# A change to a kernel

A Trainium2 kernel in raw Bass. Each change is traced through the code before it is run; then its result is given, and at the end why.

## The inputs

The reference program's inputs, by name, type and shape:

~~~text
L0_attn_hidden_states: float32 [8, 512, 128]
L0_attn_norm_w: float32 [128]
L0_attn_in_proj_w: float32 [128, 5152]
L0_attn_conv_w: float32 [3072, 4]
L0_attn_conv_b: float32 [3072]
L0_attn_dt_bias: float32 [32]
L0_attn_A_log: float32 [32]
L0_attn_D: float32 [32]
L0_attn_gate_norm_w: float32 [2048]
L0_attn_out_proj_w: float32 [2048, 128]
L0_ffn_ln1_g: float32 [128]
L0_ffn_ln1_b: float32 [128]
L0_ffn_w1: float32 [512, 128]
L0_ffn_b1: float32 [512]
L0_ffn_ln2_g: float32 [512]
L0_ffn_ln2_b: float32 [512]
L0_ffn_w2: float32 [128, 512]
L0_ffn_b2: float32 [128]
~~~

## The kernel

This version passes the check below. Parts that the changes do not touch are left out, as marked.

~~~python
from contextlib import ExitStack
import concourse.bass as bass
from concourse import mybir
F32 = mybir.dt.float32
F32R = mybir.dt.float32r
BF16 = mybir.dt.bfloat16
ALU = mybir.AluOpType
ACT = mybir.ActivationFunctionType
AX_X = mybir.AxisListType.X
P = 128
NB, S, DM = 8, 512, 128
H, HP, G, NS, KW = 32, 64, 8, 64, 4
DI = H * HP
CH = S // P
NCH = NB * CH
UNITS, R = G // 2, 4
SLOTS = UNITS * R
TILES = 10
CONVS = 6
HID = 512
HT = HID // P
EPS = 1e-5
MAGIC = 1.5 * 2.0 ** 23
Z0, X0, B0, C0, DT0 = 0, DI, 2 * DI, 2 * DI + G * NS, 2 * DI + 2 * G * NS
DPROJ = DT0 + H
PLAN = [[2, 3], [0, 1], [4], [5]]
CONV_ORDER = [(q, t) for q in range(UNITS) for r in range(R) for t in PLAN[r]]
NCONV = len(CONV_ORDER)
def tap_numbers():
    found, n = {}, 0
    for q in range(UNITS):
        for r in range(R):
            for shift in range(1, KW):
                for t in PLAN[r]:
                    found[q, t, shift] = n
                    n += 1
    return found
TAP = tap_numbers()
NTAP = len(TAP)
LAG_SSD, LAG_M, LAG_STATE, LAG_Y, LAG_SUM, LAG_VAR, LAG_FACTOR, LAG_NORM, LAG_OUT = 4, 5, 6, 7, 8, 12, 13, 14, 15
QUANT_SLOT = 7
XN_SLOT = 8
XO_SLOT = LAG_OUT
def back(b, n, lag):
    m = n - lag
    while m < 0:
        b, m = b - 1, m + SLOTS
    if isinstance(b, int) and not 0 <= b < NB:
        return None
    return b, m
def following(b):
    return None if isinstance(b, int) and b + 1 >= NB else b + 1
# ... lines 53 to 70 left out
MISC = misc_plan()
PROJ = [(4 * q + r, t) for q in range(UNITS) for r in range(R) for t in PLAN[r] + ["z"]]
assert len(PROJ) % 2 == 0
def proj_position(n, t):
    return PROJ.index((n, t))
assert len(MISC) % 2 == 0
def build(nc, hid_in, norm_w, in_w, conv_w, conv_b, dt_bias, a_log, d_skip, gnorm_w, out_w,
          ln1_g, ln1_b, w1, b1, ln2_g, ln2_b, w2, b2, out):
    ctx = ExitStack()
    with ctx:
        def sb(name, shape, dt=F32):
            return ctx.enter_context(nc.sbuf_tensor(name, shape, dt))
        def pb(name, shape, dt=F32):
            return ctx.enter_context(nc.psum_tensor(name, shape, dt))
        def sem(name):
            return ctx.enter_context(nc.semaphore(name))
# ... lines 87 to 117 left out
        xn_dram = nc.dram_tensor("xn_scratch", (P, NCH, DM), F32, kind="Internal").ap()
        res_dram = nc.dram_tensor("residual_scratch", (P, NCH, DM), F32, kind="Internal").ap()
        x1_dram = nc.dram_tensor("x1_scratch", (P, NCH, DM), F32, kind="Internal").ap()
# ... lines 121 to 124 left out
        conv = sb("conv", [P, 4, S])
# ... lines 126 to 128 left out
        cbs = sb("cbs", [P, 2, S])
# ... lines 130 to 136 left out
        gated = sb("gated", [P, 2, R, S])
# ... lines 138 to 144 left out
        def xn_of(ring, b):
            return ring[:, bass.ds(b % 2, 1), :].rearrange("p a s -> p (a s)")
        def chan_of(q, t):
            return 0 if t == 0 else 1 + (CONVS - 1) * (q % 2) + t - 1
        bank = [pb(f"bank{i}", [P, S]) for i in range(8)]
# ... lines 150 to 154 left out
        gflat = gated[:, :, :, :].rearrange("p a b s -> p (a b s)")
# ... lines 156 to 202 left out
        x1_stored = sem("x1_stored")
# ... lines 204 to 236 left out
        out_copied = sem("out_copied")
        xo_ready = sem("xo_ready")
        x1_done = sem("x1_done")
        pr_scan = sem("pr_scan")
        dt_aux = sem("dt_aux")
        out_step = sem("out_step")
        f_loaded = [sem("f_loaded_even"), sem("f_loaded_odd")]
        f_xstats = sem("f_xstats")
        f_xaggr = sem("f_xaggr")
        f_xeps = sem("f_xeps")
        f_xr = sem("f_xr")
        f_xn = sem("f_xn")
        f_xb = sem("f_xb")
        f_t = sem("f_t")
        f_tcopy = sem("f_tcopy")
        f_mm1 = sem("f_mm1")
        f_h = sem("f_h")
        f_gelu = sem("f_gelu")
        f_hstats = sem("f_hstats")
        f_haggr = sem("f_haggr")
        f_heps = sem("f_heps")
        f_hr = sem("f_hr")
        f_nrm = sem("f_nrm")
        f_nt = sem("f_nt")
        f_ntcopy = sem("f_ntcopy")
        f_mm2 = sem("f_mm2")
        f_out = sem("f_out")
        f_stored = [sem("f_stored_even"), sem("f_stored_odd")]
        b_load = sem("b_load")
        q_load = sem("q_load")
        q_ones = sem("q_ones")
        q_abs = sem("q_abs")
        q_tot = sem("q_tot")
        q_step = sem("q_step")
        q_t = sem("q_t")
        q_copied = sem("q_copied")
        def after(eng, s, per, b, i):
            if isinstance(b, int) and b * per + i + 1 <= 0:
                return
            eng.wait_ge(s, b * per + (i + 1))
        def raw_t(i):
            return work[:, 1024 * i:1024 * i + 1024].rearrange("p (c d) -> p c d", d=DM)
        qw, qt = conv[:, 0:2, :], conv[:, 2:4, :]
        ones = xn_stage[:, 0, :]
        qs = xn_stage[:, 1, :]
        fx = gated[:, 0, 0:2, :].rearrange("p a (c d) -> p a c d", d=DM)
        fxb = gated[:, 0, 2:4, :].rearrange("p a (c d) -> p a c d", d=DM)
        fo = gated[:, 1, 0:2, :].rearrange("p a (c d) -> p a c d", d=DM)
        fxn = xdt[:, 0, :].rearrange("p (c d) -> p c d", d=DM)
        fxt = xdt[:, 1, :]
        bias1 = xdt[:, 2, :]
        bias2 = xdt[:, 3, 0:DM]
        fh = gate[:, :, :]
        fge = lm[:, :, :, :].rearrange("p (k a) b s -> p k (a b) s", k=2)
        fnt = cdec[:, :, :]
        fst = sq[:, :]
        bn_x = fst[:, 0:6 * CH].rearrange("p (c k) -> p c k", k=6)
        mv_x = fst[:, 32:32 + 2 * CH].rearrange("p (c k) -> p c k", k=2)
        ve_x, r_x = fst[:, 48:48 + CH], fst[:, 64:64 + CH]
        bn_h = fst[:, 128:128 + 6 * CH].rearrange("p (c k) -> p c k", k=6)
        mv_h = fst[:, 160:160 + 2 * CH].rearrange("p (c k) -> p c k", k=2)
        ve_h, r_h = fst[:, 176:176 + CH], fst[:, 192:192 + CH]
        h_bank = (bank[1], bank[2], bank[6], bank[7])
        def ffn_steps(step, loop):
            for i in range(-1, 2):
                step(i, i % 2, i // 2)
            with loop(1, NB // 2 - 1) as k:
                step(k * 2, 0, k)
                step(k * 2 + 1, 1, k)
            for i in range(NB - 2, NB + 2):
                step(i, i % 2, i // 2)
        def there(i, shift):
            return not isinstance(i, int) or 0 <= i + shift < NB
        def reach(eng, s, value, per, more=0):
            if isinstance(value, int) and value * per + more <= 0:
                return
            eng.wait_ge(s, value * per + more)
        def tile_sources(q):
            found = []
            bsrc = raw_w2[:, P * q:P * q + P]
            csrc = raw_w2[:, G * NS + P * q:G * NS + P * q + P]
            found.append((0, (bsrc, lambda w: w[:, q, 0, :])))
            found.append((1, (csrc, lambda w: w[:, q, 1, :])))
            for t0, at in ((2, X0), (CONVS, Z0)):
                src = raw_w[:, at + 512 * q:at + 512 * q + 512].rearrange("p (a r d) -> p r a d", a=2, r=R)
                found.append((t0, (src, lambda w, t0=t0: w[:, q, t0:t0 + R, :].rearrange("p r (a d) -> p r a d", a=2))))
            return found
        NSMALL = 3 + 2 * UNITS * 4 + 4 + 4
        def misc_position(kind, n, k=0):
            return [j for j, x in enumerate(MISC) if x[0] == n and x[1] == kind][k]
        def misc_of(kind, n, k=0):
            return misc_bank[misc_position(kind, n, k) % 2][:, :]
        block = ctx.enter_context(nc.Block())
        @block.sync
        def _(sp):
# ... lines 332 to 336 left out
            with nc.allow_non_contiguous_dma(reason="small parameters"):
                sp.dma_start(nw[:, :], norm_w.rearrange("(p o) -> p o", o=1)).then_inc(small_loaded, 16)
                sp.dma_start(dtb[:, :], dt_bias.rearrange("(o h) -> o h", o=1).broadcast_to([P, H])).then_inc(small_loaded, 16)
                sp.dma_start(alog[:, :], a_log.rearrange("(o h) -> o h", o=1).broadcast_to([P, H])).then_inc(small_loaded, 16)
                for a in range(2):
                    half = slice(HP * a, HP * a + HP)
                    for q in range(UNITS):
# ... lines 344 to 349 left out
                        sp.dma_start(dskip[half, R * q:R * q + R],
                                     d_skip.rearrange("(q a r) -> q a r", q=UNITS, a=2)[q, a:a + 1].broadcast_to([HP, R])).then_inc(small_loaded, 16)
                for t, at in ((0, DI), (1, DI + G * NS)):
                    sp.dma_start(cw[:, :, t, :], conv_w[at:at + G * NS].rearrange("(q p) k -> p q k", p=P)).then_inc(small_loaded, 16)
# ... lines 354 to 360 left out
                for q in range(UNITS):
                    sp.dma_start(w_out[HP * a:HP * a + HP, R * q:R * q + R, :], src[:, q]).then_inc(wo_loaded, 16)
            for i in range(4):
                sp.wait_ge(resid, i + 1)
                sp.dma_start(res_dram[:, 8 * i:8 * i + 8, :], xg[i]).then_inc(res_stored, 16)
                sp.wait_ge(xn_done, i + 1)
                sp.dma_start(xn_dram[:, 8 * i:8 * i + 8, :], xc[i]).then_inc(xn_stored, 16)
            sp.wait_ge(res_stored, 64)
            sp.wait_ge(xn_stored, 64)
            def batch(b):
                if following(b) is not None:
                    sp.wait_ge(xnt_ready, b + 1)
                    sp.dma_start(xn_stage[:, :, :], xn_dram[:, bass.ds((b + 1) * CH, CH), :]).then_inc(staged, 16)
                if not (isinstance(b, int) and b == 0):
                    sp.wait_ge(x1_done, b)
                    sp.dma_start(x1_dram[:, bass.ds((b - 1) * CH, CH), :], r_stage[:, :, :]).then_inc(x1_stored, 16)
                    sp.wait_ge(x1_stored, b * 16)
                if not (isinstance(b, int) and b == NB):
                    sp.dma_start(r_stage[:, :, :], res_dram[:, bass.ds(b * CH, CH), :]).then_inc(res_loaded, 16)
            batch(0)
            with sp.Fori(1, NB - 1) as b:
                batch(b)
            batch(NB - 1)
            sp.wait_ge(silu_done, NB * NCONV)
            sp.dma_start(qw[:, 0, :].rearrange("p (t d) -> p t d", d=DM), w1.rearrange("(t p) d -> p t d", p=P)).then_inc(q_load, 16)
            sp.dma_start(qw[:, 1, :], w2).then_inc(q_load, 16)
            batch(NB)
            sp.dma_start(bias1[:, :], b1.rearrange("(o h) -> o h", o=1).broadcast_to([P, HID])).then_inc(b_load, 16)
            sp.dma_start(bias2[:, :], b2.rearrange("(o h) -> o h", o=1).broadcast_to([P, DM])).then_inc(b_load, 16)
            out_v = out.rearrange("b (c p) d -> b p c d", p=P)
            def store(j, par):
                sp.wait_ge(f_out, j + 1)
                sp.dma_start(out_v[bass.ds(j, 1)].rearrange("b p c d -> p (b c) d"), fo[:, par, :, :]).then_inc(f_stored[par], 16)
            def step(i, par, k):
                if there(i, 1):
                    reach(sp, f_xn, i, CH)
                    reach(sp, f_xb, i, 1)
                    sp.dma_start(fx[:, 1 - par, :, :], x1_dram[:, bass.ds((i + 1) * CH, CH), :]).then_inc(f_loaded[1 - par], 16)
                if there(i, -2):
                    store(i - 2, par)
            ffn_steps(step, sp.Fori)
            for par in range(2):
                sp.wait_ge(f_stored[par], 16 * (NB // 2))
        @block.gpsimd
        def _(gp):
            gp.memset(ident4[:, :], 0.0).then_inc(consts, 1)
            gp.memset(ident_b[:, :], 0.0).then_inc(consts, 1)
            gp.memset(sel[:, :, :], 0.0).then_inc(consts, 1)
            gp.memset(neghalf[:, :], -0.5).then_inc(consts, 1)
            gp.memset(inv_dm[:, :], 1.0 / DM).then_inc(consts, 1)
            gp.memset(eps_c[:, :], EPS).then_inc(consts, 1)
            gp.memset(one_c[:, :], 1.0).then_inc(consts, 1)
            gp.memset(zeros, 0.0).then_inc(consts, 1)
            gp.memset(blockones[:, :], 0.0).then_inc(consts, 1)
            gp.memset(hbd[:, :, :, :], 0.0).then_inc(consts, 1)
            gp.wait_ge(consts, 10)
            gp.affine_select(out=ident_b[:, :], in_=ident_b[:, :], compare_op=ALU.not_equal, fill=1.0, base=0,
                             pattern=[[-1, P]], channel_multiplier=1).then_inc(consts, 1)
            i4 = ident4[:, :].rearrange("p (c i) -> p c i", c=CH)
            gp.affine_select(out=i4, in_=i4, compare_op=ALU.not_equal, fill=1.0, base=0,
                             pattern=[[0, CH], [-1, P]], channel_multiplier=1).then_inc(consts, 1)
            for k in range(3):
                gp.wait_ge(consts, 12 + UNITS * k)
                part = sel[32 * k:32 * k + 32, :, :]
                part = part.rearrange("k (q r) (a c) -> k q r a c", r=R, a=2)
                for q in range(UNITS):
                    gp.affine_select(out=part[:, q], in_=part[:, q], compare_op=ALU.not_equal, fill=1.0, base=-8 * q,
                                     pattern=[[-1, R], [-4, 2], [0, P]], channel_multiplier=1).then_inc(consts, 1)
            for a in range(2):
                gp.wait_ge(consts, 12 + 3 * UNITS + a)
                gp.memset(blockones[HP * a:HP * a + HP, a:a + 1], 1.0).then_inc(consts, 1)
            gp.wait_ge(consts, 26)
            def rsqrt_chain(s, n0, vsum, r1, r2, rr, width):
                inv, eps, exponent = inv_dm[:, 0:width], eps_c[:, 0:width], neghalf[:, 0:width]
                gp.tensor_tensor(r2, vsum, inv, ALU.mult).then_inc(s, 1)
                gp.wait_ge(s, n0 + 1)
                gp.tensor_tensor(r1, r2, eps, ALU.add).then_inc(s, 1)
                gp.wait_ge(s, n0 + 2)
                gp.tensor_tensor(r1, r1, exponent, ALU.pow).then_inc(s, 1)
# ... lines 440 to 443 left out
                gp.wait_ge(s, n0 + 5)
                gp.tensor_tensor(r2, r2, eps, ALU.add).then_inc(s, 1)
                gp.wait_ge(s, n0 + 6)
                gp.tensor_tensor(r2, r2, exponent, ALU.pow).then_inc(s, 1)
# ... lines 448 to 454 left out
            for i in range(4):
                gp.wait_ge(t_done, i + 1)
                gp.tensor_tensor(xg[i], xg[i], raw_t(i), ALU.add).then_inc(resid, 1)
            gp.wait_ge(pr_split, 5)
            gp.wait_ge(xnlo, NB)
            def slot(b, n):
                q, r = divmod(n, R)
                if back(b, n, LAG_NORM) is not None:
                    bb, m = back(b, n, LAG_NORM)
                    v = m // R
                    after(gp, rbc_copied, UNITS, bb, v)
                    after(gp, sq_done, SLOTS, bb, m)
                    gp.tensor_tensor(gated[:, v % 2, m % R, :], gated[:, v % 2, m % R, :], rbs[:, :], ALU.mult).then_inc(normed, 1)
                ssd = back(b, n, LAG_M)
                if ssd is not None:
                    bb, m = ssd
                    mq, mr = divmod(m, R)
                    after(gp, xdt_done, SLOTS, bb, m)
                    after(gp, scanned, 2 * SLOTS, bb, 2 * m + 1)
                    after(gp, s_ready, SLOTS, bb, m - 2)
                    for a in range(2):
                        ldec = (lm[:, mr, a, :].rearrange("p (c i) -> p c i", c=CH)[:, 0:CH - 1, P - 1:P]
                                .broadcast_to([P, CH - 1, HP]))
                        gp.tensor_tensor(xw[:, mr % 2, :, HP * a:HP * a + HP],
                                         xdt[:, mr, :].rearrange("p (c d) -> p c d", c=CH)[:, 0:CH - 1, HP * a:HP * a + HP],
                                         ldec, ALU.mult).then_inc(xw_done, 1)
                    after(gp, cb_copied, 2 * UNITS, bb, 2 * mq + 1)
                    after(gp, xw_done, 2 * SLOTS, bb, 2 * m + 1)
                    gp.tensor_tensor(lm[:, mr, :, :], lm[:, mr, :, :], cbs[:, :, :], ALU.mult).then_inc(m_done, 1)
                yy = back(b, n, LAG_SUM)
                if yy is not None and yy[1] % R > 0:
                    bb, m = yy
                    after(gp, sq_done, SLOTS, bb, m)
                    after(gp, ssum_step, 3 * UNITS, bb, 3 * (m // R) + m % R - 2)
                    gp.tensor_tensor(ssum[:, m // R % 2, :], ssum[:, m // R % 2, :], sq[:, :], ALU.add).then_inc(ssum_step, 1)
                if r == 0 and back(b, n, LAG_VAR) is not None:
                    bb, m = back(b, n, LAG_VAR)
                    v = m // R
                    after(gp, var_copied, UNITS, bb, v)
                    after(gp, rexp_done, UNITS, bb, v - 1)
                    gp.tensor_tensor(rtok[:, :], vtok[:, :], neghalf[:, 0:2 * CH], ALU.pow).then_inc(rstd_done, 1)
            for n in range(SLOTS):
                slot(0, n)
            with gp.Fori(1, NB - 1) as b:
                for n in range(SLOTS):
                    slot(b, n)
            for b in (NB - 1, NB):
                for n in range(SLOTS):
                    slot(b, n)
            gp.wait_ge(xo_ready, NB)
            gp.wait_ge(b_load, 32)
            def step(i, par, k):
                if there(i, 1):
                    reach(gp, f_xaggr, i, CH, 2 * CH)
                    gp.tensor_tensor(ve_x, mv_x[:, :, 1], eps_c[:, 0:CH], ALU.add).then_inc(f_xeps, 1)
                    reach(gp, f_xeps, i, 1, 2)
                    reach(gp, f_xn, i, CH, CH)
                    gp.tensor_tensor(r_x, ve_x, neghalf[:, 0:CH], ALU.pow).then_inc(f_xr, 1)
                if there(i, -1):
                    reach(gp, f_haggr, i, CH)
                    gp.tensor_tensor(ve_h, mv_h[:, :, 1], eps_c[:, 0:CH], ALU.add).then_inc(f_heps, 1)
                    reach(gp, f_heps, i, 1)
                    reach(gp, f_nrm, i, CH, -CH)
                    gp.tensor_tensor(r_h, ve_h, neghalf[:, 0:CH], ALU.pow).then_inc(f_hr, 1)
                if there(i, 0):
                    reach(gp, f_loaded[par], k, 16, 16)
                    reach(gp, f_out, i, 1, -1)
                    gp.tensor_tensor(fxb[:, par, :, :], fx[:, par, :, :],
                                     bias2[:, :].unsqueeze(1).broadcast_to([P, CH, DM]), ALU.add).then_inc(f_xb, 1)
            ffn_steps(step, gp.Fori)
        @block.scalar
        def _(act):
            for i in range(4):
                act.wait_ge(cent, i + 1)
                act.activation(raw_t(i), xc[i], ACT.Square).then_inc(sqd, 1)
            act.wait_ge(w_norm, 1)
            act.activation(wdt_hi[:, :], raw_w2[:, DT0 - 4096:DT0 - 4096 + H], ACT.Copy).then_inc(w_split_dt, 1)
            act.wait_ge(w_norm, 2)
            for q in range(UNITS):
                for t0, src in tile_sources(q):
                    act.activation(src[1](w_hi), src[0], ACT.Copy).then_inc(whi, 1)
            for b in range(NB):
                act.wait_ge(xn_t, b + 1)
                if b >= 2:
                    act.wait_ge(dt_mm, b - 1)
                act.activation(xn_hi[:, b % 2, :], bank[b % 2][:, :], ACT.Copy).then_inc(xnhi, 1)
            act.wait_ge(dtstep_v, 2)
            act.activation(aexp[:, :, :], aexp[:, :, :], ACT.Exp).then_inc(dtstep_a, 1)
            act.wait_ge(dtstep_v, 4)
            act.activation(wk[1], wk[1], ACT.Exp, scale=-1.0).then_inc(dtstep_a, 1)
            act.wait_ge(dtstep_v, 20)
            act.activation(wk[4], wk[4], ACT.Exp, scale=-1.0).then_inc(dtstep_a, 1)
            for i in range(NB):
                act.wait_ge(da_t, i + 1)
                act.activation(da_parts[:, S * i:S * i + S], bank[i % 2][0:96, 0:S // 2].bitcast(BF16), ACT.Copy).then_inc(da_copied, 1)
            act.wait_ge(wo_loaded, 16 * 2 * UNITS)
            act.wait_ge(small_loaded, NSMALL * 16)
# ... lines 552 to 555 left out
            act.wait_ge(xnt_ready, 1)
            act.activation(xn_hi[:, 0, :], bank[6][:, :], ACT.Copy).then_inc(hi_done, 1)
            def slot(b, n):
                q, r = divmod(n, R)
                real = not (isinstance(b, int) and b == NB)
                if real:
                    for t in PLAN[r]:
                        ci = CONV_ORDER.index((q, t))
                        after(act, proj_ready, NCONV, b, ci)
                        after(act, silu_done, NCONV, b, ci - 4)
                        act.activation(conv[:, ci % 4, :], proj_bank[proj_position(n, t) % 2][:, :], ACT.Identity,
                                       scale=cw[:, q, t, KW - 1:KW], bias=cb_bias[:, q, t:t + 1]).then_inc(acc_init, 1)
                prev = back(b, n, 1)
                if prev is not None:
                    bb, m = prev
                    pq, prr = divmod(m, R)
                    for t in PLAN[prr]:
                        i = CONV_ORDER.index((pq, t))
                        after(act, tap, NTAP, bb, TAP[pq, t, KW - 1])
                        if t == 0:
                            after(act, bt_ready, UNITS, bb, pq - 1)
                            after(act, cb_ready, 2 * UNITS, bb, 2 * (pq - 1) + 1)
                        elif t == 1:
                            after(act, cdec_done, SLOTS, bb, 4 * (pq - 2) + 3)
                        else:
                            after(act, skipped, SLOTS, bb, 4 * (pq - 2) + t - 2)
                        act.activation(chan[:, chan_of(pq, t), :], conv[:, i % 4, :], ACT.Silu).then_inc(silu_done, 1)
                st = back(b, n, LAG_STATE + 1)
                if st is not None:
# ... lines 585 to 591 left out
                if yy is not None:
# ... lines 593 to 599 left out
                    else:
                        after(act, ssum_step, 3 * UNITS, bb, 3 * v + m % R - 2)
                        dst = sq[:, :]
                    act.activation(dst, gated[:, v % 2, m % R, :], ACT.Square).then_inc(sq_done, 1)
                if r == 1 and back(b, n, LAG_FACTOR) is not None:
                    bb, m = back(b, n, LAG_FACTOR)
                    v = m // R
                    after(act, rstd_done, UNITS, bb, v)
                    after(act, rbc_ready, UNITS, bb, v - 1)
                    act.activation(rexp[:, :, :], rtok[:, :].unsqueeze(2).broadcast_to([P, 2 * CH, HP]), ACT.Copy).then_inc(rexp_done, 1)
                ssd = back(b, n, LAG_SSD)
                if n == XN_SLOT and following(b) is not None:
# ... lines 612 to 625 left out
                if r == 1 and back(b, n, LAG_M) is not None:
# ... lines 627 to 631 left out
                    for a in range(2):
                        after(act, cb_ready, 2 * UNITS, bb, 2 * v + a)
                        after(act, m_done, SLOTS, bb, m - 1)
                        act.activation(cbs[:, a, :], misc_of("cb", n, a), ACT.Copy).then_inc(cb_copied, 1)
                if ssd is not None:
                    bb, m = ssd
# ... lines 638 to 658 left out
            for k in range(2):
                act.wait_ge(q_t, k + 1)
                act.activation((w1t, w2t)[k][:, :], bank[k][:, :], ACT.Copy).then_inc(q_copied, 1)
            def step(i, par, k):
                if there(i, 0):
                    for c in range(CH):
                        reach(act, f_h, i, CH, c + 1)
                        reach(act, f_nt, i, HT, -HT)
                        act.activation(fge[:, par, c, :], fh[:, c, :], ACT.Gelu).then_inc(f_gelu, 1)
                if there(i, 1):
                    reach(act, f_t, i, 1, 2)
                    reach(act, f_mm1, i, CH, CH)
                    act.activation(fxt, bank[0][:, :], ACT.Identity, scale=fg1[:, :], bias=fb1[:, :]).then_inc(f_tcopy, 1)
                if there(i, -1):
                    for t in range(HT):
                        reach(act, f_nt, i, HT, t + 1 - HT)
                        reach(act, f_mm2, i, 1, -1)
                        act.activation(fnt[:, t, :], bank[3 + t % 2][:, :], ACT.Identity, scale=fg2[:, t:t + 1],
                                       bias=fb2[:, t:t + 1]).then_inc(f_ntcopy, 1)
# ... lines 678 to 680 left out
        def _(dve):
            V = nc.vector
            dve.wait_ge(x_loaded, 64)
            for i in range(4):
                V.tensor_reduce(stat[:, 8 * i:8 * i + 8], xg[i], AX_X, ALU.add).then_inc(mean_sum, 1)
            dve.wait_ge(mean_sum, 4)
            V.tensor_scalar(stat[:, 32:64], stat[:, 0:32], 1.0 / DM, None, ALU.mult).then_inc(mean_sum, 1)
            dve.wait_ge(mean_sum, 5)
            for i in range(4):
# ... lines 690 to 692 left out
            for i in range(4):
                dve.wait_ge(sqd, i + 1)
                V.tensor_reduce(stat[:, 64 + 8 * i:72 + 8 * i], raw_t(i), AX_X, ALU.add).then_inc(sq_sum, 1)
            dve.wait_ge(w_loaded, 32)
            dve.wait_ge(small_loaded, NSMALL * 16)
# ... lines 698 to 721 left out
            def chain(ins):
                nonlocal step
                step += 1
                ins.then_inc(dtstep_v, 1)
                dve.wait_ge(dtstep_v, step)
# ... lines 727 to 735 left out
            for k in range(2):
                V.tensor_tensor(raw3[:, 16 * k:16 * k + 16, :], bank[2 + k][:, :].rearrange("p (c h) -> p c h", h=H),
                                dtb[:, :].unsqueeze(1).broadcast_to([P, 16, H]), ALU.add).then_inc(dt_raw, 1)
            dve.wait_ge(dt_raw, 2)
            chain(V.tensor_scalar(wk[1], wk[0], -1.0, None, ALU.mult))
# ... lines 741 to 755 left out
            w4 = wk[4].rearrange("p (c h) -> p c h", h=H)
            V.tensor_tensor(w4, dt_all[:, :, :], aexp[:, 0:1, :].broadcast_to([P, NCH, H]), ALU.mult).then_inc(dt_aux, 1)
            dve.wait_ge(dt_aux, 2)
            V.tensor_scalar(wk[4], wk[4], 200.0, None, ALU.min).then_inc(dt_aux, 1)
# ... lines 760 to 769 left out
            for i in range(NB):
                dve.wait_ge(pr_t, i + 1)
                for c in range(CH):
                    at = S * i + P * c
                    V.tensor_tensor_scan(prod[:, at:at + P], bank[2 + i % 2][0:H, P * c:P * c + P], zeros[:, :], 1.0,
                                         ALU.mult, ALU.add).then_inc(pr_scan, 1)
            dve.wait_ge(pr_scan, NCH)
            res = work[0:H, 0:4096]
            V.tensor_copy(pr_parts[0:H, :], prod).then_inc(pr_split, 1)
# ... lines 779 to 788 left out
            dve.wait_ge(hi_done, 1)
            V.tensor_tensor(xn_lo[:, 0, :], bank[6][:, :], xn_hi[:, 0, :].bitcast(F32), ALU.subtract).then_inc(lo_done, 1)
            def slot(b, n):
                q, r = divmod(n, R)
                real = not (isinstance(b, int) and b == NB)
                ssd = back(b, n, LAG_SSD)
                if ssd is not None:
# ... lines 796 to 798 left out
                    for a in range(2):
                        after(dve, bc_ready, 3 * SLOTS, bb, 3 * m + a)
                        V.tensor_tensor_scan(lm[:, mr, a, :], bc_bank[(3 * m + a) % 2][:, :], ident4[:, :], 0.0,
                                             ALU.mult, ALU.add).then_inc(scanned, 1)
                if ssd is not None:
                    bb, m = ssd
# ... lines 805 to 811 left out
                if real:
                    for shift in range(1, KW):
                        for t in PLAN[r]:
# ... lines 815 to 819 left out
                            V.scalar_tensor_tensor(out=conv[:, ci % 4, shift:S], in0=proj_bank[i % 2][:, 0:S - shift],
                                                   scalar=cw[:, q, t, KW - 1 - shift:KW - shift],
                                                   in1=conv[:, ci % 4, shift:S], op0=ALU.mult, op1=ALU.add).then_inc(tap, 1)
                st = back(b, n, LAG_STATE)
                if st is not None:
# ... lines 825 to 830 left out
                    for c in range(1, CH - 1):
                        after(dve, hstep, 3 * SLOTS, bb, 3 * m + c - 1)
                        V.scalar_tensor_tensor(out=hpk[:, m % 2, c, :], in0=hpk[:, m % 2, c - 1, :],
                                               scalar=pend[:, m % R, c:c + 1], in1=sbank[:, NS * c:NS * c + NS],
                                               op0=ALU.mult, op1=ALU.add).then_inc(hstep, 1)
                if ssd is not None:
                    bb, m = ssd
                    mr = m % R
                    after(dve, bc_ready, 3 * SLOTS, bb, 3 * m + 2)
                    pbank = bc_bank[(3 * m + 2) % 2]
                    V.tensor_copy(pend[:, mr, :].unsqueeze(2),
                                  pbank[:, :].rearrange("p (c i) -> p c i", c=CH)[:, :, P - 1:P]).then_inc(pend_done, 1)
                    V.tensor_tensor(cdec[:, mr, :], pbank[:, :], chan[:, chan_of(mq, 1), :], ALU.mult).then_inc(cdec_done, 1)
                yy = back(b, n, LAG_Y)
                if yy is not None:
# ... lines 846 to 848 left out
                    after(dve, out_step, SLOTS, bb, m - 8)
                    V.scalar_tensor_tensor(out=gated[:, v % 2, mr, :], in0=chan[:, chan_of(v, 2 + mr), :],
                                           scalar=dskip[:, m:m + 1], in1=y_bank[:, :],
                                           op0=ALU.mult, op1=ALU.add).then_inc(skipped, 1)
                    after(dve, gate_done, SLOTS, bb, m)
                    after(dve, skipped, SLOTS, bb, m)
                    V.tensor_tensor(gated[:, v % 2, mr, :], gated[:, v % 2, mr, :], gate[:, mr, :],
                                    ALU.mult).then_inc(gated_done, 1)
                if n == XN_SLOT and following(b) is not None:
                    after(dve, hi_done, 1, b, 1)
                    V.tensor_tensor(xn_of(xn_lo, following(b)), misc_of("xn", n), xn_of(xn_hi, following(b)).bitcast(F32),
                                    ALU.subtract).then_inc(lo_done, 1)
                if n == XO_SLOT and back(b, n, SLOTS) is not None:
                    bb, _ = back(b, n, SLOTS)
                    after(dve, xo_ready, 1, bb, 0)
                    dve.wait_ge(res_loaded, bb * 16 + 16)
                    xs = r_stage[:, :, :]
                    V.tensor_tensor(xs, misc_of("xo", n).rearrange("p (c d) -> p c d", d=DM), xs, ALU.add).then_inc(x1_done, 1)
            for n in range(SLOTS):
                slot(0, n)
# ... lines 869 to 871 left out
            def quantise():
                qn = 0
                def qchain(ins):
                    nonlocal qn
                    qn += 1
                    ins.then_inc(q_step, 1)
                    dve.wait_ge(q_step, qn)
                V.memset(ones, 1.0).then_inc(q_ones, 1)
                dve.wait_ge(q_tot, 1)
                mean, scale, inv = qs[:, 4:6], qs[:, 8:10], qs[:, 12:14]
                qchain(V.tensor_scalar(mean, bank[0][:, 0:2], 1.0 / (HID * DM), EPS, ALU.mult, ALU.max))
                qchain(V.reciprocal(scale, mean))
                qchain(V.reciprocal(inv, scale))
                for k in range(2):
                    w, t = qw[:, k, :], qt[:, k, :]
                    qchain(V.tensor_scalar(t, w, scale[:, k:k + 1], 2.0, ALU.mult, ALU.min))
                    qchain(V.tensor_scalar(t, t, -2.0, MAGIC, ALU.max, ALU.add))
                    qchain(V.tensor_scalar(t, t, MAGIC, None, ALU.subtract))
                    qchain(V.tensor_scalar(t, t, 1.0, -1.0, ALU.min, ALU.max))
                    qchain(V.scalar_tensor_tensor(out=t, in0=t, scalar=inv[:, k:k + 1], in1=w, op0=ALU.mult, op1=ALU.subtract))
                    qchain(V.tensor_tensor(w, w, t, ALU.add))
            for b in (NB - 1, NB):
                for n in range(SLOTS):
                    slot(b, n)
                    if (b, n) == (NB, QUANT_SLOT):
                        quantise()
            dve.wait_ge(xo_ready, NB)
            def step(i, par, k):
                def last_aggr(mv, bn, s):
                    V.bn_aggr(mv[:, CH - 1, :], bn[:, CH - 1, :]).then_inc(s, 1)
                if there(i, 1):
                    for c in range(CH):
                        if c == 0:
                            reach(dve, f_loaded[1 - par], k + par, 16, 16)
                            reach(dve, f_xn, i, CH, CH)
                        else:
                            reach(dve, f_xstats, i, CH, CH + c)
                        V.bn_stats(bn_x[:, c, :], fx[:, 1 - par, c, :]).then_inc(f_xstats, 1)
                        if c > 0:
                            V.bn_aggr(mv_x[:, c - 1, :], bn_x[:, c - 1, :]).then_inc(f_xaggr, 1)
                    reach(dve, f_xstats, i, CH, 2 * CH)
                    if not there(i, 0):
                        last_aggr(mv_x, bn_x, f_xaggr)
                if there(i, 0):
                    for c in range(CH):
                        reach(dve, f_mm1, i, CH, c + 1)
                        reach(dve, f_gelu, i, CH, c + 1 - CH)
                        V.tensor_tensor(fh[:, c, :], h_bank[c][:, :], bias1[:, :], ALU.add).then_inc(f_h, 1)
                        if c == 0 and there(i, 1):
                            last_aggr(mv_x, bn_x, f_xaggr)
                if there(i, -1):
                    for c in range(CH):
                        reach(dve, f_gelu, i, CH, c + 1 - CH)
                        reach(dve, f_hstats, i, CH, c - CH)
                        if c == 0:
                            reach(dve, f_nrm, i, CH, -CH)
                        V.bn_stats(bn_h[:, c, :], fge[:, 1 - par, c, :]).then_inc(f_hstats, 1)
                        if c > 0:
                            V.bn_aggr(mv_h[:, c - 1, :], bn_h[:, c - 1, :]).then_inc(f_haggr, 1)
                    reach(dve, f_hstats, i, CH)
                if there(i, -2):
                    reach(dve, f_mm2, i, 1, -1)
                    reach(dve, f_xb, i, 1, -1)
                    reach(dve, f_stored[par], k - 2, 16, 16)
                    V.tensor_tensor(fo[:, par, :, :], bank[5][:, :].rearrange("p (c d) -> p c d", d=DM),
                                    fxb[:, par, :, :], ALU.add).then_inc(f_out, 1)
                if there(i, -1):
                    last_aggr(mv_h, bn_h, f_haggr)
                if there(i, 1):
                    reach(dve, f_xr, i, 1, 2)
                    reach(dve, f_t, i, 1, 1)
                    for c in range(CH):
                        V.tensor_scalar(fxn[:, c, :], fx[:, 1 - par, c, :], mv_x[:, c, 0:1], r_x[:, c:c + 1],
                                        ALU.subtract, ALU.mult).then_inc(f_xn, 1)
                if there(i, -1):
                    reach(dve, f_hr, i, 1)
                    for c in range(CH):
                        V.tensor_scalar(fge[:, 1 - par, c, :], fge[:, 1 - par, c, :], mv_h[:, c, 0:1], r_h[:, c:c + 1],
                                        ALU.subtract, ALU.mult).then_inc(f_nrm, 1)
            dve.wait_ge(b_load, 32)
            ffn_steps(step, dve.Fori)
        @block.tensor
        def _(pe):
            MM, TR = nc.tensor.matmul, nc.tensor.transpose
            pe.wait_ge(consts, 26)
            pe.wait_ge(w_split_dt, 2)
            def dt_products(b):
                pe.wait_ge(xnlo, b + 1)
                for c in range(CH):
                    dst = bank[2 + b // 4][:, H * (CH * (b % 4) + c):H * (CH * (b % 4) + c + 1)]
                    tok = slice(P * c, P * c + P)
                    MM(dst, xn_hi[:, b % 2, tok], wdt_hi[:, :], start=True, stop=False)
                    MM(dst, xn_lo[:, b % 2, tok], wdt_hi[:, :], start=False, stop=False)
                    last = MM(dst, xn_hi[:, b % 2, tok], wdt_lo[:, :], start=False, stop=True)
                last.then_inc(dt_mm, 1)
            for b in range(NB):
                pe.wait_ge(xn_done, b // 2 + 1)
                if b >= 2:
                    pe.wait_ge(xnlo, b - 1)
                for c in range(CH):
                    last = TR(bank[b % 2][:, P * c:P * c + P], xc[b // 2][:, CH * (b % 2) + c, :], ident)
                last.then_inc(xn_t, 1)
                if b >= 1:
                    dt_products(b - 1)
            dt_products(NB - 1)
            pe.wait_ge(dtstep_a, 3)
            pe.wait_ge(dt_raw, 2)
            for i in range(NB):
                if i >= 2:
                    pe.wait_ge(pr_scan, CH * (i - 1))
                for c in range(CH):
                    at = (CH * i + c) * H
                    last = TR(bank[2 + i % 2][0:H, P * c:P * c + P], wk[4][:, at:at + H], ident)
                last.then_inc(pr_t, 1)
            pe.wait_ge(da_split_done, 1)
            for i in range(NB):
                if i >= 2:
                    pe.wait_ge(da_copied, i - 1)
                for c in range(CH):
                    at = (CH * i + c) * 3 * H
                    last = TR(bank[i % 2][0:96, 0:S // 2].bitcast(BF16)[:, P * c:P * c + P], da_split[:, at:at + 3 * H], ident_b[:, :])
                last.then_inc(da_t, 1)
            pe.wait_ge(da_copied, NB + 1)
# ... lines 995 to 997 left out
            def misc_free(b, n, kind, k=0):
                at = misc_position(kind, n, k)
                bb = b
                while True:
                    at -= 2
                    if at < 0:
                        at, bb = at + len(MISC), bb - 1
                        if isinstance(bb, int) and bb < 0:
                            return
                    pn, pkind, lag, pk = MISC[at]
# ... lines 1008 to 1014 left out
                if pkind == "cb":
                    after(pe, cb_copied, 2 * UNITS, wb, 2 * (wm // R) + pk)
                elif pkind == "bt":
                    after(pe, bt_copied, UNITS, wb, wm // R)
                elif pkind == "xt":
                    after(pe, xdt_done, SLOTS, wb, wm)
                elif pkind == "s":
                    after(pe, hstep, 3 * SLOTS, wb, 3 * wm + 2)
                elif pkind == "var":
                    after(pe, var_copied, UNITS, wb, wm // R)
                elif pkind == "rbc":
                    after(pe, rbc_copied, UNITS, wb, wm // R)
                elif pkind == "xo":
                    after(pe, x1_done, 1, wb, 0)
            def proj_free(b, i):
                bb = b
                while True:
                    i -= 2
                    if i < 0:
                        i, bb = i + len(PROJ), bb - 1
                        if isinstance(bb, int) and bb < 0:
                            return
                    pn, pt = PROJ[i]
# ... lines 1038 to 1044 left out
            def transpose_xn(src, dst):
                for c in range(CH):
                    last = TR(dst[:, P * c:P * c + P], src[:, c, :], ident)
                last.then_inc(xnt_ready, 1)
# ... lines 1049 to 1063 left out
            def spread(bb, m, k):
                i = 3 * m + k
                pm, pk = divmod(i - 2, 3)
                if pk < 2:
                    after(pe, scanned, 2 * SLOTS, bb, 2 * pm + pk)
                else:
                    after(pe, cdec_done, SLOTS, bb, pm)
                first = (0, P, HP)[k]
                MM(bc_bank[i % 2][:, :], sel[:, m, first:first + P], (pr_parts if k == 2 else da_parts)[:, bass.ds(bb * S, S)],
                   start=True, stop=True).then_inc(bc_ready, 1)
# ... lines 1074 to 1182 left out
            for b in (NB - 1, NB):
                for n in range(SLOTS):
                    slot(b, n)
                    if (b, n) == (NB, QUANT_SLOT):
                        pe.wait_ge(q_abs, 2)
                        pe.wait_ge(q_ones, 1)
                        MM(bank[0][:, 0:2], ones, qs[:, 0:2], start=True, stop=True).then_inc(q_tot, 1)
            for k in range(2):
                pe.wait_ge(q_step, 9 + 6 * k)
# ... lines 1192 to 1194 left out
            pe.wait_ge(q_copied, 2)
            def step(i, par, k):
                if there(i, -2):
                    reach(pe, f_ntcopy, i, HT, -HT)
                    reach(pe, f_out, i, 1, -2)
                    for c in range(CH):
                        for t in range(HT):
                            last = MM(bank[5][:, P * c:P * c + P], fnt[:, t, P * c:P * c + P], w2t[:, P * t:P * t + P],
                                      start=(t == 0), stop=(t == HT - 1))
                    last.then_inc(f_mm2, 1)
                if there(i, 1):
                    reach(pe, f_xn, i, CH, 2 * CH)
                    reach(pe, f_tcopy, i, 1, 1)
                    for c in range(CH):
                        last = TR(bank[0][:, P * c:P * c + P], fxn[:, c, :], ident)
                    last.then_inc(f_t, 1)
                    reach(pe, f_tcopy, i, 1, 2)
                    for c in range(CH):
                        reach(pe, f_h, i, CH, c + 1)
                        MM(h_bank[c][:, :], fxt[:, P * c:P * c + P], w1t[:, :], start=True, stop=True).then_inc(f_mm1, 1)
                if there(i, -1):
                    for t in range(HT):
                        reach(pe, f_nrm, i, CH)
                        reach(pe, f_ntcopy, i, HT, t - 1 - HT)
                        for c in range(CH):
                            last = TR(bank[3 + t % 2][:, P * c:P * c + P], fge[:, 1 - par, c, P * t:P * t + P], ident)
                        last.then_inc(f_nt, 1)
            ffn_steps(step, pe.Fori)
_INS = ["L0_attn_hidden_states", "L0_attn_norm_w", "L0_attn_in_proj_w", "L0_attn_conv_w", "L0_attn_conv_b",
# ... lines 1224 to 1226 left out
def kernel(**inputs):
# ... lines 1228 to 1232 left out
    for name in _INS:
        a = _np.ascontiguousarray(inputs[name])
        arrays[f"in_{name}"] = a
        args.append(nc.dram_tensor(f"in_{name}", a.shape, mybir.dt.from_np(a.dtype), kind="ExternalInput").ap())
    out = nc.dram_tensor("out_tokens", (NB, S, DM), F32, kind="ExternalOutput").ap()
# ... lines 1238 to 1241 left out
~~~

## The check

Each version is built for the chip and then run in the instruction-level simulator with its race detector on. The run must end, and the outputs must be finite and agree with the reference within bounds. A version can fail by a data race, a semaphore race, a deadlock, NaN or inf, wrong values, a read of memory that it has not written, or a refusal by the build. The simulator fills memory that was never written with NaN and refuses most reads of bytes that still belong to an earlier tile.

## Change 1, to the kernel above

~~~diff
--- before.py
+++ after.py
@@ -261,7 +261,7 @@
         f_ntcopy = sem("f_ntcopy")
         f_mm2 = sem("f_mm2")
         f_out = sem("f_out")
-        f_stored = [sem("f_stored_even"), sem("f_stored_odd")]
+        f_stored = sem("f_stored")
         b_load = sem("b_load")
         q_load = sem("q_load")
         q_ones = sem("q_ones")
@@ -279,9 +279,8 @@
         qw, qt = conv[:, 0:2, :], conv[:, 2:4, :]
         ones = xn_stage[:, 0, :]
         qs = xn_stage[:, 1, :]
-        fx = gated[:, 0, 0:2, :].rearrange("p a (c d) -> p a c d", d=DM)
-        fxb = gated[:, 0, 2:4, :].rearrange("p a (c d) -> p a c d", d=DM)
-        fo = gated[:, 1, 0:2, :].rearrange("p a (c d) -> p a c d", d=DM)
+        fx = conv[:, 0:2, :].rearrange("p a (c d) -> p a c d", d=DM)
+        fres = gflat.rearrange("p (c d) -> p c d", d=DM)
         fxn = xdt[:, 0, :].rearrange("p (c d) -> p c d", d=DM)
         fxt = xdt[:, 1, :]
         bias1 = xdt[:, 2, :]
@@ -385,22 +384,23 @@
             sp.dma_start(qw[:, 0, :].rearrange("p (t d) -> p t d", d=DM), w1.rearrange("(t p) d -> p t d", p=P)).then_inc(q_load, 16)
             sp.dma_start(qw[:, 1, :], w2).then_inc(q_load, 16)
             batch(NB)
-            sp.dma_start(bias1[:, :], b1.rearrange("(o h) -> o h", o=1).broadcast_to([P, HID])).then_inc(b_load, 16)
-            sp.dma_start(bias2[:, :], b2.rearrange("(o h) -> o h", o=1).broadcast_to([P, DM])).then_inc(b_load, 16)
             out_v = out.rearrange("b (c p) d -> b p c d", p=P)
-            def store(j, par):
+            def store(j):
                 sp.wait_ge(f_out, j + 1)
-                sp.dma_start(out_v[bass.ds(j, 1)].rearrange("b p c d -> p (b c) d"), fo[:, par, :, :]).then_inc(f_stored[par], 16)
+                sp.dma_start(out_v[bass.ds(j, 1)].rearrange("b p c d -> p (b c) d"), fres[:, bass.ds(j * CH, CH), :]).then_inc(f_stored, 16)
             def step(i, par, k):
                 if there(i, 1):
                     reach(sp, f_xn, i, CH)
-                    reach(sp, f_xb, i, 1)
                     sp.dma_start(fx[:, 1 - par, :, :], x1_dram[:, bass.ds((i + 1) * CH, CH), :]).then_inc(f_loaded[1 - par], 16)
+                if isinstance(i, int) and i == -1:
+                    sp.dma_start(bias1[:, :], b1.rearrange("(o h) -> o h", o=1).broadcast_to([P, HID])).then_inc(b_load, 16)
+                if isinstance(i, int) and i == 0:
+                    sp.dma_start(bias2[:, :], b2.rearrange("(o h) -> o h", o=1).broadcast_to([P, DM])).then_inc(b_load, 16)
+                    sp.dma_start(fres, x1_dram).then_inc(b_load, 16)
                 if there(i, -2):
-                    store(i - 2, par)
+                    store(i - 2)
             ffn_steps(step, sp.Fori)
-            for par in range(2):
-                sp.wait_ge(f_stored[par], 16 * (NB // 2))
+            sp.wait_ge(f_stored, 16 * NB)
         @block.gpsimd
         def _(gp):
             gp.memset(ident4[:, :], 0.0).then_inc(consts, 1)
@@ -502,7 +502,6 @@
                 for n in range(SLOTS):
                     slot(b, n)
             gp.wait_ge(xo_ready, NB)
-            gp.wait_ge(b_load, 32)
             def step(i, par, k):
                 if there(i, 1):
                     reach(gp, f_xaggr, i, CH, 2 * CH)
@@ -516,11 +515,9 @@
                     reach(gp, f_heps, i, 1)
                     reach(gp, f_nrm, i, CH, -CH)
                     gp.tensor_tensor(r_h, ve_h, neghalf[:, 0:CH], ALU.pow).then_inc(f_hr, 1)
-                if there(i, 0):
-                    reach(gp, f_loaded[par], k, 16, 16)
-                    reach(gp, f_out, i, 1, -1)
-                    gp.tensor_tensor(fxb[:, par, :, :], fx[:, par, :, :],
-                                     bias2[:, :].unsqueeze(1).broadcast_to([P, CH, DM]), ALU.add).then_inc(f_xb, 1)
+                if isinstance(i, int) and i == 0:
+                    gp.wait_ge(b_load, 48)
+                    gp.tensor_tensor(fres, fres, bias2[:, :].unsqueeze(1).broadcast_to([P, NCH, DM]), ALU.add).then_inc(f_xb, 1)
             ffn_steps(step, gp.Fori)
         @block.scalar
         def _(act):
@@ -916,6 +913,8 @@
                     for c in range(CH):
                         reach(dve, f_mm1, i, CH, c + 1)
                         reach(dve, f_gelu, i, CH, c + 1 - CH)
+                        if isinstance(i, int) and i == 0:
+                            dve.wait_ge(b_load, 16)
                         V.tensor_tensor(fh[:, c, :], h_bank[c][:, :], bias1[:, :], ALU.add).then_inc(f_h, 1)
                         if c == 0 and there(i, 1):
                             last_aggr(mv_x, bn_x, f_xaggr)
@@ -929,26 +928,26 @@
                         if c > 0:
                             V.bn_aggr(mv_h[:, c - 1, :], bn_h[:, c - 1, :]).then_inc(f_haggr, 1)
                     reach(dve, f_hstats, i, CH)
-                if there(i, -2):
-                    reach(dve, f_mm2, i, 1, -1)
-                    reach(dve, f_xb, i, 1, -1)
-                    reach(dve, f_stored[par], k - 2, 16, 16)
-                    V.tensor_tensor(fo[:, par, :, :], bank[5][:, :].rearrange("p (c d) -> p c d", d=DM),
-                                    fxb[:, par, :, :], ALU.add).then_inc(f_out, 1)
-                if there(i, -1):
-                    last_aggr(mv_h, bn_h, f_haggr)
                 if there(i, 1):
                     reach(dve, f_xr, i, 1, 2)
                     reach(dve, f_t, i, 1, 1)
                     for c in range(CH):
                         V.tensor_scalar(fxn[:, c, :], fx[:, 1 - par, c, :], mv_x[:, c, 0:1], r_x[:, c:c + 1],
                                         ALU.subtract, ALU.mult).then_inc(f_xn, 1)
+                        if c == 0 and there(i, -1):
+                            last_aggr(mv_h, bn_h, f_haggr)
+                elif there(i, -1):
+                    last_aggr(mv_h, bn_h, f_haggr)
+                if there(i, -2):
+                    reach(dve, f_mm2, i, 1, -1)
+                    dve.wait_ge(f_xb, 1)
+                    place = fres[:, bass.ds((i - 2) * CH, CH), :]
+                    V.tensor_tensor(place, bank[5][:, :].rearrange("p (c d) -> p c d", d=DM), place, ALU.add).then_inc(f_out, 1)
                 if there(i, -1):
                     reach(dve, f_hr, i, 1)
                     for c in range(CH):
                         V.tensor_scalar(fge[:, 1 - par, c, :], fge[:, 1 - par, c, :], mv_h[:, c, 0:1], r_h[:, c:c + 1],
                                         ALU.subtract, ALU.mult).then_inc(f_nrm, 1)
-            dve.wait_ge(b_load, 32)
             ffn_steps(step, dve.Fori)
         @block.tensor
         def _(pe):
~~~

### Trace

1. The diff, hunk by hunk.
- `f_stored` becomes one semaphore instead of a pair by parity.
- `fx` moves from `gated[:, 0, 0:2]` to `conv[:, 0:2, :]`. `fxb` and `fo` go. `fres` is all of `gflat`, viewed as (c, d).
- SP: the bias loads move into steps -1 and 0, `fres` is filled from `x1_dram` on `b_load`, the `f_xb` wait goes, stores read `fres`, and the final wait is `f_stored` 16·NB.
- GpSimd: the early `b_load` wait goes. One add over `fres` at i == 0 follows `b_load` 48.
- DVE: `b_load` 16 is waited at i == 0. The output add moves after the `fxn` block and works in place on `fres`. `last_aggr(mv_h…)` moves.

2. `f_stored`. Eight stores add 16 each, and the only wait is `sp.wait_ge(f_stored, 16 * NB)` = 128, the full total. No partial value is waited on, so the merge of the two semaphores is harmless.

3. Shapes. `gated` is [P, 2, 4, 512], so `gflat` has 4096 elements per partition. `fres` is [P, 32, 128], equal to NCH·DM. `x1_dram` is (P, 32, 128). The slice `bass.ds(j * CH, CH)` covers four chunks, and j = 7 ends at 32. No new SBUF tensor is made. The GpSimd add has only SBUF operands. The DVE add takes one PSUM input (`bank[5]`) and one SBUF input, which is within the Trainium skill's PSUM limit of one PSUM tensor input.

4. Is `gated` free when `fres` is loaded? SP passes `batch(NB)`, which has `sp.wait_ge(x1_done, b)` with b = 8. The eighth `x1_done` is DVE's add at slot (NB, 15), after `xo_ready` for the last batch, whose product uses the normed gated tiles. DVE's writes of gated are earlier, and GpSimd's `normed` multiplies feed that product. The product's own lines are left out. The data source is complete too: `sp.wait_ge(x1_stored, b * 16)` is 128, all eight stores.

5. `fres` among its users. GpSimd waits for 48 on `b_load`, the total of three loads. It then adds `bias2` and raises `f_xb` to 1, and DVE waits `f_xb` 1 before each in-place add. SP stores j after `f_out` j + 1. Adds for different j touch different chunks. That chain is closed.

6. Who last uses `conv[:, 0:2, :]`, the new home of `fx`? The diff keeps `qw, qt = conv[:, 0:2, :], conv[:, 2:4, :]`, so `fx[:, 0]` has the bytes of `qw[:, 0, :]` (w1) and `fx[:, 1]` those of `qw[:, 1, :]` (w2). `quantise` ends each k with `qchain(V.tensor_tensor(w, w, t, ALU.add))`, so the quantised weight stands in `qw`. The count is 3 + 6 = 9 for k = 0 and 15 for k = 1.

7. PE consumes those counts: `pe.wait_ge(q_step, 9 + 6 * k)`, after the loop over all slots of batch NB. ACT then has `act.wait_ge(q_t, k + 1)` and copies `bank[k]` into `w1t`, `w2t`. The PE instructions between (1192 to 1194) are left out. The printed ends, `q_step` in and `bank[k]` out, leave `qw[:, k]` as the finished weight to be carried into the bank, so PE reads `conv[:, 0:2]` there.

8. Is the first `fx` load ordered after that PE read? At i = -1, par = 1 and 1 - par = 0: `reach(sp, f_xn, i, CH)` has value -4 and returns without a wait. The load into `conv[:, 0, :]` goes out at once. At i = 0, par = 0, the value is 0, so again no wait, and `conv[:, 1, :]` is overwritten.

9. What does SP know by then? Its last waits are `silu_done` 8·NCONV, `x1_done` 8 and `x1_stored` 128. `x1_done` 8 follows DVE's slot (NB, 15). DVE ran `quantise()` after slot 7 with a wait on every `q_step`, so DVE's own accesses to `qw` are finished. PE's part in `x1_done` is only the xo product, issued inside the slot loop. The reads of `qw` come after that loop in PE's program. SP never waits on `q_t` or `q_copied`.

10. Could another route order them? DVE's slot (NB, 15) waits `xo_ready`, not `q_t`. ACT's `q_copied` is waited on by PE alone. So SP can write `conv[:, 0]` while PE has yet to read w1, or while it reads it. The x1 store between gives some time in practice but no order. In the old code `fx` lay in `gated`, where step 4's wait covered the readers; the move lost that cover.

11. `b_load`. SP issues `bias1` at step -1, then at step 0, with no wait, `bias2` and `fres`, each adding 16. DVE waits `dve.wait_ge(b_load, 16)`. The Trainium skill's DMA page says DMAs in flight on one semaphore let a later DMA's early engine completions fill an earlier one's count, and that completion is not FIFO per issuing engine. The old wait was for 32, the total.

12. `fx` in the steady state. The load at step i writes `fx[1 - par]` after `f_xn` 4i. Those bytes were last read by the `fxn` loop of step i - 2, whose total is 4i. `fxb`, the other old reader of `fx`, is gone, so dropping `f_xb` is sound.

13. The moved output add. At step i it reads `bank[5]` after `f_mm2` i - 1. PE's `f_mm2` for this step comes first in its step and needs `f_ntcopy` 4i - 4 and `f_out` i - 2, both from earlier steps. The `fxn` block before it needs `f_t` i + 1 and `f_xr`, neither of which depends on this `f_out`. No cycle appears.

14. `last_aggr(mv_h…)`. It comes after one `fxn` instruction, or in the `elif`, and still precedes the wait on `f_hr` in the same step. GpSimd's `f_xr` precedes its `f_haggr` wait in program order, so that does not block either.

15. Weighing. One fault stands. The `fx` load over `qw` is unordered with PE's read of the weights on every schedule, and its access comes first, at step -1. The `b_load` 16 wait is reached only at step 0, after the first matmuls. The forecast is a data race on `conv[:, 0:2, :]`.

Verdict before the run: it fails with a data race (chance of passing: 5 in 100).

### Result

The version failed with a data race.

~~~text
RaceCondition: Single-core race (core 0)
WRITE(conv) without proper synchronization with prior op READ(conv) which is PE instruction #5058, but this WRITE is only synchronized with PE instructions through #5057. The current op is SDMA packets on HWDGE queue of SP (qSPDynamicHW) engines 0,1,2,3,4,5,6,7,8,9,10,11,12,13,14,15 (#90 on engine 0).
Prior Instruction I-9068 :  PE Matmult wait:S[q_step]>=9 out=[dt.float32@bank0_set:[[512, 128], [1, 128]]] in=[dt.float32@ident4_set:[[512, 128], [1, 128]], dt.float32@conv_set:[[2048, 128], [1, 128]]] start_tensor_calc=True stop_tensor_calc=True is_transpose=True tile_size=(128, 128) tile_position=(0, 0) 
Current Instruction I-177 :  SP DMACopy wait:S[x1_stored]>=128 out=[dt.float32@conv_set:[[2048, 128], [1, 512]]] in=[dt.float32@x1_scratch_set:[[4096, 128], [1, 512]]] queue=qSPDynamicHW mode=Copy oob_is_err=True cce_op=AluOpType.bypass single_packet=False ant_dge_precooked=True  update:S[f_loaded_even]+=16
~~~

## Trying a fix

Steps 8 to 10 found it: the WRITE is the `f_loaded_even` load, holding only `x1_stored` 128; the READ is PE's transpose behind `q_step` 9. SP must wait for both `q_t` counts. The patch also has SP wait for the first 16 on `b_load` before more loads are issued, for caution.

~~~diff
--- before.py
+++ after.py
@@ -385,4 +385,5 @@
             sp.dma_start(qw[:, 1, :], w2).then_inc(q_load, 16)
             batch(NB)
+            sp.wait_ge(q_t, 2)
             out_v = out.rearrange("b (c p) d -> b p c d", p=P)
             def store(j):
@@ -396,4 +397,5 @@
                     sp.dma_start(bias1[:, :], b1.rearrange("(o h) -> o h", o=1).broadcast_to([P, HID])).then_inc(b_load, 16)
                 if isinstance(i, int) and i == 0:
+                    sp.wait_ge(b_load, 16)
                     sp.dma_start(bias2[:, :], b2.rearrange("(o h) -> o h", o=1).broadcast_to([P, DM])).then_inc(b_load, 16)
                     sp.dma_start(fres, x1_dram).then_inc(b_load, 16)
~~~

`q_t` 2 puts both weight transposes before either `fx` load, and PE reaches it without any load that SP now delays. The wait on `b_load` 16 orders the increments of `bias2` and `fres` after the ones that DVE counts; the total stays 48. No cycle appears, since `bias1` is issued one step earlier. The left-out producer of `q_t` and a hidden reader of the newly used half of `gated` are the remaining risks, both small. Chance of passing: 88 in 100.

The patched version passed the check.

The pass confirms that `q_t` 2 orders the weight reads before the `fx` loads, as the try guessed of left-out lines; a chip did not run it. The patch cures this, and its wait is wider than tile 0 needs: tile 0's load could follow `q_t` 1. The newly used part of `gated` is `gated[:, 1, 2:4]`, a quarter of it and not the half that the try names, since `fx`, `fxb` and `fo` held the rest. No run tested the `b_load` hunk alone; a separate semaphore for `bias1` would also serve.

## Why change 1 failed

A write must be ordered after every earlier read of those bytes, and where a DMA that one engine issues writes what another engine reads, a semaphore path has to give that order; this follows from the message and from the Trainium skill's overview of independent engines. Before the change `fx` lay in `gated`, apart from `qw`, so these loads needed no order after the weight transposes. On a chip activations could replace w1 before PE reads it (not run).

A caution for `b_load`: where the waiting engine does not already know the increments it counts to be complete, increments that a wait does not count should be ordered after that wait or after the increments it counts.

The trace in hindsight. The forecast was right. Steps 8, 9 and 10 decided it, and they hold: the load at step -1 has no wait that reaches PE's weight read. Step 7 inferred the read from the printed ends around the left-out PE lines; the message confirms it for k = 0. Step 4 also leaned on left-out product lines.

The wait that step 11 looks at, `dve.wait_ge(b_load, 16)` with three loads on one semaphore, was never reported by a run. The patched version changes its setting in the same patch, so its pass does not show what this check would have said of it. DVE's earlier wait on `f_loaded[1]` 16, given in step 11, covers `bias1`. The pass also leaves the checks of steps 12 to 14 without a reported fault.

To carry over. When a buffer is moved onto bytes that an alias such as `qw` still names, list the alias's last reader and writer on each engine and check that the first new DMA write waits on something no earlier than their completion, above all where a loop's first trips skip their waits.
